# A change to a kernel

A Trainium2 kernel in raw Bass. Each change is traced through the code before it is run; then its result is given, and at the end why.

## The inputs

From the reference program:

~~~python
kernel_name = 'mk_vit_tower_d2_tok_img256_r4_19ad4b'
~~~

The reference program's inputs, by name, type and shape:

~~~text
x: float32 [2, 64, 64, 64]
L0_tok_conv1_w: float32 [16, 64]
L0_tok_conv1_b: float32 [16]
L0_tok_bn_gamma: float32 [16]
L0_tok_bn_beta: float32 [16]
L0_tok_bn_mean: float32 [16]
L0_tok_bn_var: float32 [16]
L0_tok_conv2_w: float32 [9, 16]
L0_tok_conv2_b: float32 [9]
L0_attn_Wq: float32 [64, 64]
L0_attn_bq: float32 [64]
L0_attn_Wk: float32 [64, 64]
L0_attn_bk: float32 [64]
L0_attn_Wv: float32 [64, 64]
L0_attn_bv: float32 [64]
L0_attn_beta: float32 [2]
L0_ffn_Wr: float32 [64, 8]
L0_ffn_W1s: float32 [64, 256]
L0_ffn_b1s: float32 [256]
L0_ffn_W2s: float32 [256, 64]
L0_ffn_b2s: float32 [64]
L0_ffn_W1p: float32 [8, 64, 256]
L0_ffn_b1p: float32 [8, 256]
L0_ffn_W2p: float32 [8, 256, 64]
L0_ffn_b2p: float32 [8, 64]
L1_attn_Wqkv: float32 [64, 192]
L1_attn_bqkv: float32 [192]
L1_ffn_ln1_w: float32 [64]
L1_ffn_ln2_w: float32 [64]
L1_ffn_wq: float32 [64, 64]
L1_ffn_wk: float32 [32, 64]
L1_ffn_wv: float32 [32, 64]
L1_ffn_wo: float32 [64, 64]
L1_ffn_router_w: float32 [8, 64]
L1_ffn_w1: float32 [8, 170, 64]
L1_ffn_w2: float32 [8, 64, 170]
L1_ffn_w3: float32 [8, 170, 64]
~~~

## The kernel

This version passes the check below. Parts that the changes do not touch are left out, as marked.

~~~python
from contextlib import ExitStack
import numpy as np
import concourse.bass as bass
from concourse import mybir
ALU = mybir.AluOpType
ACT = mybir.ActivationFunctionType
F32 = mybir.dt.float32
BF16 = mybir.dt.bfloat16
AX = mybir.AxisListType
P = 128
B = 2
C = 64
S = 64
N = C * S
NT = N // P
T = B * NT
QB = 512
NQ = N // QB
SUB = QB // P
# ... lines 20 to 24 left out
NH, NKV, HD = 4, 2, 16
ALPHA = float(np.float32(0.99))
NEG = -1e30
def stage_semaphores(nc, ctx, prefix):
    taken = []
    def zero():
        nc.clear_and_free_semaphores(taken)
        nc.all_engine_barrier()
    ctx.callback(zero)
    def sem(name):
        taken.append(nc.alloc_semaphore(prefix + name))
        return taken[-1]
    return sem
# ... lines 38 to 40 left out
    CH = B * N // QB
    with ExitStack() as ctx:
        sb = lambda n, s, d=F32: ctx.enter_context(nc.sbuf_tensor(n, s, d))
        ps = lambda n, s, d=F32: ctx.enter_context(nc.psum_tensor(n, s, d))
        sem = stage_semaphores(nc, ctx, "")
        rows = [sb(f"x_rows{i}", [P, B, NT, S + 2]) for i in range(3)]
        xc = sb("x_chan", [C, B * N])
# ... lines 48 to 58 left out
        zeroed = [sem(f"zeroed{i}") for i in range(3)]
# ... lines 60 to 66 left out
        half = CH // 2
# ... lines 68 to 95 left out
            def _(pe):
                pe.wait_ge(small_in, 64)
                for n in range(CH + 1):
                    if n < CH:
                        if n % half == 0:
                            pe.wait_ge(xc_in[n // half], 16)
                        if n >= 2:
                            pe.wait_ge(y_ready, n - 1)
                        pe.matmul(y_ps[n % 2][:, :], w1[:, :], xc[:, n * QB:(n + 1) * QB],
                                  start=True, stop=True).then_inc(y_mm, 1)
                    if n:
                        m = n - 1
                        if m >= 2:
                            pe.wait_ge(wd_ready, m - 1)
                        pe.wait_ge(y_ready, m + 1)
                        pe.matmul(wd_ps[m % 2][:, :], w2[:, :], y[:, m % 2, :],
                                  start=True, stop=True).then_inc(wd_mm, 1)
            @block.scalar
            def _(act):
                act.wait_ge(bn_ready, 1)
                act.activation(bn[:, 6:7], bn[:, 5:6], ACT.Sqrt).then_inc(bn_ready, 1)
                act.wait_ge(bn_ready, 5)
                for n in range(CH + 1):
                    if n < CH:
                        act.wait_ge(y_mm, n + 1)
                        if n >= 2:
                            act.wait_ge(wd_mm, n - 1)
                        act.activation(y[:, n % 2, :], y_ps[n % 2][:, :], ACT.Relu, bias=bn[:, 7:8],
                                       scale=bn[:, 6:7]).then_inc(y_ready, 1)
                    if n:
                        m = n - 1
                        act.wait_ge(wd_mm, m + 1)
                        act.activation(wd[:, m // half, (m % half) * QB:(m % half + 1) * QB], wd_ps[m % 2][:, :],
                                       ACT.Identity, bias=b2[:, 0:1]).then_inc(wd_ready, 1)
# ... lines 130 to 150 left out
            def _(pool):
                pool.memset(rows[2][:, :, :, :], 0.0).then_inc(zeroed[2], 1)
                taps(pool, g_step, prod_g, DVE_T, NT)
            @block.vector
            def _(dve):
                dve.memset(rows[1][:, :, :, 0:S + 2:S + 1], 0.0).then_inc(zeroed[1], 1)
                dve.memset(rows[0][:, :, :, :], 0.0).then_inc(zeroed[0], 1)
                dve.wait_ge(small_in, 64)
                dve.tensor_scalar(bn[:, 5:6], bn[:, 4:5], 1e-5, None, ALU.add).then_inc(bn_ready, 1)
                dve.wait_ge(bn_ready, 2)
                dve.reciprocal(bn[:, 5:6], bn[:, 6:7]).then_inc(bn_ready, 1)
                dve.wait_ge(bn_ready, 3)
                dve.tensor_tensor(bn[:, 6:7], bn[:, 5:6], bn[:, 1:2], ALU.mult)
                dve.tensor_tensor(bn[:, 7:8], bn[:, 0:1], bn[:, 3:4], ALU.subtract).then_inc(bn_ready, 1)
                dve.wait_ge(bn_ready, 4)
                dve.scalar_tensor_tensor(out=bn[:, 7:8], in0=bn[:, 7:8], scalar=bn[:, 6:7], in1=bn[:, 2:3],
                                         op0=ALU.mult, op1=ALU.add).then_inc(bn_ready, 1)
                taps(dve, v_step, prod_v, 0, DVE_T)
def norm_stage(nc, name, H, XT, ident, centred, eps, gain=None, U=None, paired=False, load=None):
    turns = U is None
    G = 16
    NG = T // G
    W = B * C if paired else C
    with ExitStack() as ctx:
        sb = lambda n, s, d=F32: ctx.enter_context(nc.sbuf_tensor(name + n, s, d))
        sem = stage_semaphores(nc, ctx, name)
        xc = sb("centred", [P, NG, G // 2, 2, C])
        sq = sb("squares", [P, 2, G // 2, 2, C])
        st = sb("stats", [P, 4, 2, G])
        tr_ps = [ctx.enter_context(nc.psum_tensor(f"{name}tr_ps{i}", [W, G * C // W // 4, QB], F32)) for i in range(2)]
        v_step, sq_ready, sd_ready = sem("v_step"), sem("sq_ready"), sem("sd_ready")
        xn_ready, transposed, xt_ready = sem("xn_ready"), sem("transposed"), sem("xt_ready")
        var_ready, xc_ready = sem("var_ready"), sem("xc_ready")
# ... lines 184 to 188 left out
        wide = lambda i, k: stat(i, k).unsqueeze(3).broadcast_to([P, G // 2, 2, C])
# ... lines 190 to 245 left out
            def _(pe):
                for g in range(NG if turns else 0):
                    pe.wait_ge(xn_ready, g + 1)
                    if g >= 2:
                        pe.wait_ge(xt_ready, g - 1)
                    for i in range(G * C // W):
                        if paired:
                            tile = xc[:, g, i, :, :].rearrange("p b c -> p (b c)")
                        else:
                            tile = xc[:, g, i // 2, i % 2, :]
                        mm = pe.transpose(tr_ps[g % 2][:, i // 4, (i % 4) * P:(i % 4 + 1) * P], tile, ident[:, :])
                    mm.then_inc(transposed, 1)
MAX_ROW = 32
BIAS_ROWS = MAX_ROW + 3
QUERY_PARTS, KEY_PARTS = (0, 0, 1, 0, 2, 1), (0, 1, 0, 2, 0, 1)
def attention0_steps():
    steps = [("k", c) for c in range(N // 1024)] + [("q", 0)]
# ... lines 263 to 297 left out
def attention0_stage(nc, t, H, XT, identb):
    steps = attention0_steps()
    blocks = B * NQ
    PROBS = 4
    setup = [s for s in steps if s[0] in "kqv"]
    with ExitStack() as ctx:
        sb = lambda n, s, d=F32: ctx.enter_context(nc.sbuf_tensor("at0_" + n, s, d))
        ps = lambda n, s, d=F32: ctx.enter_context(nc.psum_tensor("at0_" + n, s, d))
        sem = stage_semaphores(nc, ctx, "at0_")
# ... lines 307 to 315 left out
        bias, beta, bv = sb("bias", [P, 2]), sb("beta", [P, 1]), sb("bias_v", [P, C])
        probs = sb("probs", [P, PROBS, 2, QB])
# ... lines 318 to 322 left out
        rec, scaled = sb("rec", [P, SUB]), sb("scaled", [P, SUB, C])
        exp_ps = [ps(f"exp_ps{i}", [P, 2, QB]) for i in range(2)]
        max_ps = ps("max_ps", [P, 2, QB])
        o_ps = ps("o_ps", [P, QB])
        fin_ps = ps("fin_ps", [P, QB])
        w_in, table_in, rows_zero, nm_zero = sem("w_in"), sem("table_in"), sem("rows_zero"), sem("nm_zero")
# ... lines 329 to 335 left out
        o_copied, fin_mm, fin_read, fin_step = sem("o_copied"), sem("fin_mm"), sem("fin_read"), sem("fin_step")
        scratch = [nc.dram_tensor(f"at0_bias_part{i}", (P, P), BF16, kind="Internal").ap() for i in range(3)]
        turned = fin_ps[0:C + BIAS_ROWS, :].bitcast(BF16)
        fin = fin_ps[:, 0:SUB * (C + 1)].rearrange("p (s c) -> p s c", s=SUB)
        loads_w = 8
        half = lambda a, rows=C: slice(a * C, a * C + rows)
# ... lines 342 to 629 left out
    steps, units, slots_done, exp_done, tile_done = [], [], [], [], []
    pe = act = dve = pool = 0.0
    roped, rows_ready, closed_at = {}, {}, {}
    turned = pv = out = fin = 0
# ... lines 634 to 638 left out
    pv_end, out_end, rows, closed = {}, {}, 0, 0
# ... lines 640 to 699 left out
        at, _, kind = min((r for r in ready if r[0] <= soonest + 0.05), key=lambda r: r[1])
# ... lines 701 to 754 left out
def attention1_stage(nc, t, U, XT, ident, identb):
    steps = attention1_steps()
    blocks = len(BLOCK_ORDER)
    ROWS, M_PARTS, PROBS = 6 * HD, 3, 4
# ... lines 759 to 774 left out
    with ExitStack() as ctx:
        sb = lambda n, s, d=F32: ctx.enter_context(nc.sbuf_tensor("at1_" + n, s, d))
        ps = lambda n, s, d=F32: ctx.enter_context(nc.psum_tensor("at1_" + n, s, d))
        sem = stage_semaphores(nc, ctx, "at1_")
# ... lines 779 to 787 left out
        probs = sb("probs", [P, PROBS, 2, QB])
# ... lines 789 to 797 left out
        o_ps = ps("o_ps", [P, QB])
        w_in, filled, slot_mm, slot_done = sem("w_in"), sem("filled"), sem("slot_mm"), sem("slot_done")
# ... lines 800 to 802 left out
        pv_mm, o_copied = sem("pv_mm"), sem("o_copied")
        rec_ready, head_step, ones_in = sem("rec_ready"), sem("head_step"), sem("ones_in")
        half = lambda a: slice(a * C, (a + 1) * C)
        loads = [(w[half(0), :], t["at1_w"]), (w[half(1), :], t["at1_w"]), (cos[:, :, :], t["at1_cos"]),
                 (sin[:, :, :], t["at1_sin"]), (wo[:, :], t["at1_wo"]), (mask[:, :, :], t["causal_mask"])]
# ... lines 808 to 855 left out
        with nc.Block() as block:
            @block.sync
            def _(sp):
                for dst, src in loads:
                    sp.dma_start(dst, src).then_inc(w_in, 16)
                sp.dma_start(ones, t["at1_ones"].broadcast_to([M_PARTS, B * NKV * N])).then_inc(ones_in, 16)
                for g, (im, q) in enumerate(BLOCK_ORDER):
                    sp.wait_ge(nm_copied, g + 1)
                    for p in range(M_PARTS):
                        row = QT[ROWS + p:ROWS + p + 1, im, q, :, :].rearrange("p h (s t) -> p (h s) t", s=SUB)
                        sp.dma_start(row, nm_t[p * R:(p + 1) * R, :]).then_inc(rows_in, 16)
                sp.wait_ge(rows_in, 16 * M_PARTS * blocks)
# ... lines 868 to 950 left out
            def _(act):
                slot = units = 0
                act.wait_ge(filled, 2)
                for step, n, i in steps:
# ... lines 955 to 972 left out
                    elif step == "exp":
# ... lines 974 to 978 left out
                        act.activation(probs[:, units % PROBS, :, c0:QB], exp_ps[slot % 2][:, :, c0:QB], ACT.Exp,
                                       scale=HD ** -0.5).then_inc(slot_done, 1)
# ... lines 981 to 1064 left out
GATE_PARTS, BIAS_PARTS = (0, 0, 0, 1, 1, 2), (0, 1, 2, 0, 1, 0)
# ... lines 1066 to 1069 left out
    steps = [("logits", 0, 0)]
# ... lines 1071 to 1092 left out
class ExpertWeights:
    def __init__(self, nc, ctx, name, t, size, shared, gated):
        sb = lambda n, s, d=F32: ctx.enter_context(nc.sbuf_tensor(name + n, s, d))
        sem = stage_semaphores(nc, ctx, name + "load_")
# ... lines 1097 to 1102 left out
        self.tensors = wr, w1, w2, pick, rank, b1, b2
        self.router_in, self.w_in = sem("router_in"), sem("w_in")
        half = lambda a: slice(a * C, a * C + C)
# ... lines 1106 to 1111 left out
        self.loads = len(self.rest)
    def load(self, sp):
        for dst, src in self.router:
            sp.dma_start(dst, src).then_inc(self.router_in, 16)
        for dst, src in self.rest:
            sp.dma_start(dst, src).then_inc(self.w_in, 16)
def moe_stage(nc, name, H, XT, ident, identb, weights, size, shared, gated, denom_eps, residual=None, out=None):
    E = NE + shared
    NB = N // QB
# ... lines 1121 to 1124 left out
    parts = (0, 1, 2) if gated else GATE_PARTS
    GR = len(parts) * E
    GK = C
    steps = moe_steps(PER, shared)
    gates_to = lambda n: n // PER * (PER - shared) + max(n % PER - shared + 1, 0)
    with ExitStack() as ctx:
        sb = lambda n, s, d=F32: ctx.enter_context(nc.sbuf_tensor(name + n, s, d))
        ps = lambda n, s, d=F32: ctx.enter_context(nc.psum_tensor(name + n, s, d))
        sem = stage_semaphores(nc, ctx, name)
# ... lines 1134 to 1142 left out
        col = sb("cols", [P, 4, T])
        act_out = sb("act_out", [P, 2, B, QB]) if gated else None
        hid = sb("hidden", [P, HB, TPU, B, QB])
        o_sb = sb("o_sb", [P, QB])
        up = [ps(f"up{i}", [P, B, QB]) for i in range(2)]
        gate_ps = ps("gate_ps", [P, B, QB])
        o_ps = ps("o_ps", [P, QB])
        fin_ps = ps("fin_ps", [P, QB])
        router_in, w_in = weights.router_in, weights.w_in
# ... lines 1152 to 1155 left out
        cols_ready, turned, gate_in = sem("cols_ready"), sem("turned"), sem("gate_in")
# ... lines 1157 to 1159 left out
        o_copied, fin_mm, fin_read, mixed = sem("o_copied"), sem("fin_mm"), sem("fin_read"), sem("mixed")
        out_written = sem("out_written")
        half = lambda a, rows=C: slice(a * C, a * C + rows)
        fin = fin_ps[:, :].rearrange("p (s b c) -> p s b c", s=SUB, b=B)
        turned_ps = fin_ps[:, :].bitcast(BF16)
        by_tile = lambda x: x.rearrange("p (b t) c -> p t b c", b=B)
        first_ps, later_ps = (gate_ps[:, 0, :], gate_ps[:, 1, :]), (o_ps, fin_ps)
        late = [SUB + i * (NT - SUB) // LATE_LOGITS for i in range(LATE_LOGITS + 1)]
        def gating(eng, stepped, blocks):
# ... lines 1169 to 1176 left out
            def wide(a):
                return a.unsqueeze(2).broadcast_to([P, a.shape[1], NE])
# ... lines 1179 to 1182 left out
            for nb in blocks:
# ... lines 1184 to 1231 left out
                first = 0
# ... lines 1233 to 1238 left out
        with nc.Block() as block:
            @block.sync
            def _(sp):
                if not gated:
                    sp.wait_ge(b2_step, 5)
                    for a in range(2):
                        for i, part in enumerate(BIAS_PARTS):
                            sp.dma_start(b2_rows[a * C + i * E:a * C + (i + 1) * E, :],
                                         b2_part[part][:, :]).then_inc(b2_in, 16)
                if out is not None:
                    image = lambda x, b, nb: x[:, (b * NT + nb * SUB) * C:(b * NT + (nb + 1) * SUB) * C]
                    for nb in range(NB):
                        sp.wait_ge(mixed, 2 * (nb + 1))
                        for b in range(B):
                            sp.dma_start(image(out, b, nb), image(H[:, :, :].rearrange("p t f -> p (t f)"), b, nb)
                                         ).then_inc(out_written, 16)
                    sp.wait_ge(out_written, 16 * B * NB)
                sp.wait_ge(weights.router_in, 16 * 3)
            @block.tensor
            def _(pe):
                fins = turns = 0
                for step, n, i in steps:
                    nb, k = divmod(n, PER)
                    cols = slice(nb * QB, (nb + 1) * QB)
# ... lines 1263 to 1335 left out
            def _(act):
# ... lines 1337 to 1339 left out
                for step, n, i in steps:
                    k = n % PER
                    if step == "logits" and n in (0, LATE_LOGITS):
                        src, t0, t1 = (later_ps, SUB, NT) if n else (first_ps, 0, SUB)
                        act.wait_ge(logits_mm, n + 1)
                        for b in range(B):
                            act.activation(logits[:, B * t0:B * t1, :].rearrange("p (t b) e -> p b t e", b=B)[:, b],
                                           src[b][:, t0 * NE:t1 * NE].rearrange("p (t e) -> p t e", e=NE),
                                           ACT.Copy).then_inc(logits_in, 1)
                        if n == 0:
                            exponentials(slice(0, B * SUB), first_centred)
                            act.wait_ge(w_in, 16 * weights.loads)
                    elif step == "gate" and n == shared + 1:
                        exponentials(slice(B * SUB, T), rest_centred)
                    elif step == "up" and not gated:
# ... lines 1355 to 1357 left out
                        act.activation(hid[:, n % HB, i, :, :], up[i][:, :, :], ACT.Gelu,
                                       bias=b1[:, 2 * k + i:2 * k + i + 1]).then_inc(hid_ready, 1)
# ... lines 1360 to 1364 left out
                    elif step == "turn":
                        act.wait_ge(turned, n + 1)
                        act.activation(gate_t[:, n * QB:(n + 1) * QB], turned_ps[:, 0:QB], ACT.Copy).then_inc(gate_in, 1)
                    elif step == "out":
                        act.wait_ge(down_mm, (n + 1) * PER)
                        if n:
                            act.wait_ge(fin_mm, n)
                        act.activation(o_sb[:, :], o_ps[:, :], ACT.Copy).then_inc(o_copied, 1)
            @block.gpsimd
            def _(pool):
                pool.memset(gate_cols[:, :, :], 0.0).then_inc(cols_zero, 1)
                pool.memset(gate[:, :, :], 1.0).then_inc(cols_zero, 1)
                if residual is not None:
                    for nb in range(NB):
                        blk = slice(nb * SUB, (nb + 1) * SUB)
                        pool.wait_ge(mixed, 2 * nb + 1)
                        pool.tensor_tensor(by_tile(H[:, :, :])[:, blk], by_tile(H[:, :, :])[:, blk],
                                           by_tile(residual[:, :, :])[:, blk], ALU.add).then_inc(mixed, 1)
            @block.vector
            def _(dve):
                if not gated:
                    dve.wait_ge(w_in, 16 * weights.loads)
# ... lines 1387 to 1396 left out
                for step, n, i in steps:
# ... lines 1398 to 1403 left out
                    elif step == "up" and i == 1 and gated:
# ... lines 1405 to 1408 left out
                        dve.tensor_tensor(hid[:, n % HB, 0, :, :], act_out[:, n % 2, :, :], up[1][:, :, :],
                                          ALU.mult).then_inc(hid_ready, 1)
                    elif step == "gate":
# ... lines 1412 to 1415 left out
                        dve.tensor_tensor(tile, tile, gate_ps[:, :, :].unsqueeze(1).broadcast_to([P, TPU, B, QB]),
                                          ALU.mult).then_inc(weighted, 1)
# ... lines 1418 to 1421 left out
                    elif step == "fin":
                        blk = slice(n * SUB, (n + 1) * SUB)
                        dve.wait_ge(fin_mm, n + 1)
                        if residual is not None and n:
                            dve.wait_ge(mixed, 2 * n)
                        h = by_tile(H[:, :, :])[:, blk]
                        dve.tensor_tensor(h, h, fin, ALU.add).then_inc(fin_read, 1)
                        if residual is not None:
# ... lines 1430 to 1571 stand in the diff
        H = sb("H", [P, T, C])
        ident = sb("ident", [P, P])
        identb = sb("identb", [P, P], BF16)
        gains = sb("gains", [2 * C, 2])
        ident_in, gains_in, ident_cast = (
            ctx.enter_context(nc.semaphore(n)) for n in ("ident_in", "gains_in", "ident_cast"))
        with nc.Block() as block:
            @block.sync
            def _(sp):
                sp.dma_start(ident[:, :], t["ident"]).then_inc(ident_in, 16)
                for a in range(2):
                    sp.dma_start(gains[a * C:(a + 1) * C, :], t["gains"]).then_inc(gains_in, 16)
                sp.wait_ge(gains_in, 32)
            @block.vector
            def _(dve):
                dve.wait_ge(ident_in, 16)
                dve.tensor_copy(identb[:, :], ident[:, :]).then_inc(ident_cast, 1)
                dve.wait_ge(ident_cast, 1)
        involution_stage(nc, t, H)
        with ExitStack() as c2:
            XT = c2.enter_context(nc.sbuf_tensor("XT", [B * C, N], F32))
            norm_stage(nc, "ln1_", H, XT, ident, True, 1e-5, paired=True)
            attention0_stage(nc, t, H, XT, identb)
        with ExitStack() as c2:
            XT = c2.enter_context(nc.sbuf_tensor("XT2", [B * C, N], F32))
# ... lines 1597 to 1614 stand in the diff
            weights = ExpertWeights(nc, c2, "moe1_", t, F1, 0, True)
            norm_stage(nc, "rms2_", U, XT, ident, False, 1e-6, gain=gains[:, 1:2], paired=True, load=weights.load)
            moe_stage(nc, "moe1_", U, XT, ident, identb, weights, F1, 0, True, 1e-9, residual=H, out=out)
def bias_table():
    n = np.arange(N, dtype=np.float64)
    return np.stack([f(2 * np.pi * n / period) for period in (24.0, 720.0) for f in (np.cos, np.sin)]
                    ).astype(np.float32)
def key_bias_rows():
    table = bias_table()
    low_type = mybir.dt.np(BF16)
    parts, rest = [], table
    for _ in range(3):
        parts.append(rest.astype(low_type))
        rest = rest - parts[-1].astype(np.float32)
    rows = np.zeros((2, BIAS_ROWS, N), low_type)
    rows[:, 0:4 * len(KEY_PARTS)] = np.concatenate([parts[k] for k in KEY_PARTS])
    rows[0, MAX_ROW:MAX_ROW + 3] = 1
    tiles = rows.reshape(2, BIAS_ROWS, NT // 2, 2, P)
    out = np.zeros((2, C + BIAS_ROWS, NT // 2, P), low_type)
    out[:, 0:BIAS_ROWS], out[:, C:] = tiles[:, :, :, 0], tiles[:, :, :, 1]
# ... lines 1635 to 1645 stand in the diff
    return {"at1_cos": np.cos(angle), "at1_sin": np.sin(angle)}
def causal_masks():
    n = np.arange(P)
    after = (n[None, :] > n[:, None]) * np.float32(NEG)
    return np.stack([after, after.T], 1).astype(mybir.dt.np(BF16))
def output_rows(wo):
    a = np.zeros((NH, 32, NH, C + 1), np.float32)
# ... lines 1653 to 1671 left out
def layouts(i):
    f = lambda n: np.asarray(i[n])
    x = f("x")
    a = {
# ... lines 1676 to 1687 left out
        "at0_table": bias_table().reshape(P, -1),
        **key_bias_rows(),
        "rank": np.arange(NE, 0, -1, dtype=np.float32)[None],
        "moe0_router": f("L0_ffn_Wr"),
        "moe0_w1": joined_units(np.concatenate([f("L0_ffn_W1s")[None], f("L0_ffn_W1p")]).transpose(1, 0, 2)
                                ).reshape(C, -1, 2, P),
        "moe0_w2": unit_rows(np.concatenate([f("L0_ffn_W2s")[None], f("L0_ffn_W2p")])),
# ... lines 1695 to 1703 stand in the diff
        "at1_wo": output_rows(f("L1_ffn_wo")),
        **rotary_tables(),
        "causal_mask": causal_masks(),
        "at1_ones": np.ones((1, B * NKV * N), mybir.dt.np(BF16)),
        "moe1_router": f("L1_ffn_router_w").T,
        "moe1_w1": np.stack([joined_units(f(n).transpose(2, 0, 1)) for n in ("L1_ffn_w1", "L1_ffn_w3")], 2),
# ... lines 1710 to 1727 left out
~~~

## The check

Each version is built for the chip and then run in the instruction-level simulator with its race detector on. The run must end, and the outputs must be finite and agree with the reference within bounds. A version can fail by a data race, a semaphore race, a deadlock, NaN or inf, wrong values, a read of memory that it has not written, or a refusal by the build. The simulator fills memory that was never written with NaN and refuses most reads of bytes that still belong to an earlier tile.

## Change 1, to the kernel above

~~~diff
--- before.py
+++ after.py
@@ -1430,142 +1430,272 @@
                             dve.wait_ge(fin_read, n + 1)
                             dve.sem_inc(mixed, 1)
                 dve.wait_ge(fin_read, NB)
-def linear_attention_stage(nc, t, H, XT):
-    NBL = 2 * NQ
+class LinearWeights:
+    def __init__(self, nc, ctx, t):
+        sb = lambda n, s, d=F32: ctx.enter_context(nc.sbuf_tensor("lin_" + n, s, d))
+        sem = stage_semaphores(nc, ctx, "lin_load_")
+        wq, wk, wkv = sb("wq", [P, P]), sb("wk", [P, P]), sb("wkv", [P, 4 * C])
+        b_qk, b_kv = sb("b_qk", [P, 2]), sb("b_kv", [P, 4 * C])
+        decay, q_decay, k_decay = sb("decay", [P, 3 * P]), sb("q_decay", [P, 2 * P]), sb("k_decay", [P, 2])
+        self.tensors = wq, wk, wkv, b_qk, b_kv, decay, q_decay, k_decay
+        self.w_in = sem("w_in")
+        self.loads = [(wq[:, :], t["lin_wq"]), (wk[:, :], t["lin_wk"]), (wkv[:, :], t["lin_wkv"]), (b_qk[:, :], t["lin_b_qk"]),
+                      (b_kv[:, :], t["lin_b_kv"].broadcast_to([P, 4 * C])), (decay[:, :], t["lin_decay"]),
+                      (q_decay[:, :], t["lin_q_decay"].broadcast_to([P, 2 * P])), (k_decay[:, :], t["lin_k_decay"])]
+    def load(self, sp):
+        for dst, src in self.loads:
+            sp.dma_start(dst, src).then_inc(self.w_in, 16)
+def linear_attention_stage(nc, H, U, XT, ident, gain, weights):
+    L = 2 * P
+    CH = N // L
+    NB = CH // 2
+    BUFS = 3
+    ADD, CENTRE, FIRST, SCALE, SECOND, LAST, TURN = 3, 4, 5, 6, 7, 8, 9
+    steps = 2 * (NB - 1) + TURN + 1
     with ExitStack() as ctx:
         sb = lambda n, s, d=F32: ctx.enter_context(nc.sbuf_tensor("lin_" + n, s, d))
         ps = lambda n, s, d=F32: ctx.enter_context(nc.psum_tensor("lin_" + n, s, d))
         sem = stage_semaphores(nc, ctx, "lin_")
-        w = sb("w", [C, 3 * C])
-        b_qk = sb("b_qk", [P, 1])
-        b_kv = sb("b_kv", [P, 2 * C])
-        decay = sb("decay", [P, P])
-        q_decay = sb("q_decay", [C, P])
-        k_decay = sb("k_decay", [P, 1])
-        BUFS = 3
-        q_t, k_t, qd_t = (sb(n, [C, BUFS, QB]) for n in ("q_t", "k_t", "qd_t"))
-        kv = sb("kv", [P, BUFS, SUB, 2 * C])
-        kd = sb("kd", [P, 2, SUB, C])
-        pr = sb("probs", [P, 2, SUB, P])
-        state = sb("state", [C, B, NT + 1, C])
-        qk_ps, kv_ps = ps("qk_ps", [P, 2, QB]), ps("kv_ps", [P, 2, SUB, 2 * C])
-        sc_ps, st_ps, out_ps = ps("sc_ps", [P, SUB, P]), ps("st_ps", [C, SUB, C]), ps("out_ps", [P, SUB, C])
-        w_in, proj, q_ready, k_ready, kv_ready, kd_ready, qd_ready = (
-            sem(n) for n in ("w_in", "proj", "q_ready", "k_ready", "kv_ready", "kd_ready", "qd_ready"))
-        scored, pr_ready, st_mm, st_ready, out_mm, out_read, zeroed = (
-            sem(n) for n in ("scored", "pr_ready", "st_mm", "st_ready", "out_mm", "out_read", "zeroed"))
-        loads = [(w[:, :], t["lin_w"]), (b_qk[:, :], t["lin_b_qk"]), (b_kv[:, :], t["lin_b_kv"].broadcast_to([P, 2 * C])),
-                 (decay[:, :], t["lin_decay"]), (q_decay[:, :], t["lin_q_decay"].broadcast_to([C, P])),
-                 (k_decay[:, :], t["lin_k_decay"])]
-        first = lambda n: (n % B) * N + (n // B) * QB
+        wq, wk, wkv, b_qk, b_kv, decay, q_decay, k_decay = weights.tensors
+        b_q = sb("b_q", [P, 1])
+        q_t, k_t, qd_t = (sb(n, [P, BUFS, L]) for n in ("q_t", "k_t", "qd_t"))
+        kv = sb("kv", [P, BUFS, 2, 2, B, C])
+        kd = sb("kd", [P, 2, 2, B, C])
+        pr = sb("probs", [P, 2, B, 3 * P])
+        state = sb("state", [P, BUFS, P])
+        o_sb = sb("o_sb", [P, 2, L])
+        xc, xn = sb("centred", [P, 2, SUB, B, C]), sb("scaled", [P, 2, SUB, B, C])
+        sq = sb("squares", [P, 2, SUB, B, C])
+        st = sb("stats", [P, NB, 6, SUB, B])
+        qk_ps, kv_ps = ps("qk_ps", [P, 2, L]), ps("kv_ps", [P, 2, 2, B, C])
+        sc_ps, st_ps = ps("sc_ps", [P, B, QB]), ps("st_ps", [P, QB])
+        o_ps, fin_ps, tr_ps = ps("o_ps", [P, QB]), ps("fin_ps", [P, QB]), ps("tr_ps", [P, QB])
+        qk_mm, kv_mm, q_ready, k_ready, kv_ready = sem("qk_mm"), sem("kv_mm"), sem("q_ready"), sem("k_ready"), sem("kv_ready")
+        kd_ready, qd_ready, scored, pr_ready = sem("kd_ready"), sem("qd_ready"), sem("scored"), sem("pr_ready")
+        st_mm, st_ready, zeroed, b_ready = sem("st_mm"), sem("st_ready"), sem("zeroed"), sem("b_ready")
+        out_mm, o_copied, fin_mm, added = sem("out_mm"), sem("o_copied"), sem("fin_mm"), sem("added")
+        summed, mean_ready, xc_ready, sq_ready = sem("summed"), sem("mean_ready"), sem("xc_ready"), sem("sq_ready")
+        var_ready, sd_ready, rec_ready, u_ready = sem("var_ready"), sem("sd_ready"), sem("rec_ready"), sem("u_ready")
+        sq2_ready, ms_ready, rms_ready, rec2_ready = sem("sq2_ready"), sem("ms_ready"), sem("rms_ready"), sem("rec2_ready")
+        xn_ready, turned, xt_ready, var_sum, ms_sum = sem("xn_ready"), sem("turned"), sem("xt_ready"), sem("var_sum"), sem("ms_sum")
+        half = lambda a: slice(a * C, (a + 1) * C)
+        cols = lambda kt: slice(0, L) if kt == 0 else slice(L, L + P)
+        by_tile = lambda x: x[:, :, :].rearrange("p (b t) c -> p t b c", b=B)
+        wide = lambda j, i: st[:, j, i, :, :].unsqueeze(3).broadcast_to([P, SUB, B, C])
+        def block_at(n, stage):
+            j, odd = divmod(n - stage, 2)
+            return j if not odd and 0 <= j < NB else None
         with nc.Block() as block:
             @block.sync
             def _(sp):
-                for dst, src in loads:
-                    sp.dma_start(dst, src).then_inc(w_in, 16)
+                sp.wait_ge(weights.w_in, 16 * len(weights.loads))
             @block.tensor
             def _(pe):
-                pe.wait_ge(w_in, 16 * len(loads))
-                for n in range(NBL + 2):
-                    if n < NBL:
-                        if n >= 2:
-                            pe.wait_ge(q_ready, n - 1)
-                            pe.wait_ge(k_ready, n - 1)
-                            pe.wait_ge(kv_ready, n - 1)
-                        x = XT[:, first(n):first(n) + QB]
-                        pe.matmul(qk_ps[:, n % 2, :], w[:, 0:2 * C], x, start=True, stop=True)
-                        for i in range(SUB):
-                            mm = pe.matmul(kv_ps[:, n % 2, i, :], x[:, i * P:(i + 1) * P], w[:, C:3 * C],
-                                           start=True, stop=True)
-                        mm.then_inc(proj, 1)
-                    if 1 <= n <= NBL:
-                        m = n - 1
+                pe.wait_ge(weights.w_in, 16 * len(weights.loads))
+                for n in range(steps):
+                    if n < CH:
+                        x = XT[:, n * L:(n + 1) * L]
+                        if n:
+                            pe.wait_ge(q_ready, n)
+                            pe.wait_ge(k_ready, n)
+                        pe.matmul(qk_ps[:, 0, :], wq[:, :], x, start=True, stop=True)
+                        pe.matmul(qk_ps[:, 1, :], wk[:, :], x, start=True, stop=True).then_inc(qk_mm, 1)
+                        if n:
+                            pe.wait_ge(kv_ready, n)
+                        for i in range(2):
+                            mm = pe.matmul(kv_ps[:, i, :, :, :].rearrange("p k b c -> p (k b c)"), x[:, i * P:(i + 1) * P],
+                                           wkv[:, :], start=True, stop=True)
+                        mm.then_inc(kv_mm, 1)
+                    m = n - 1
+                    if 0 <= m < CH:
                         pe.wait_ge(q_ready, m + 1)
                         pe.wait_ge(k_ready, m + 1)
                         if m:
                             pe.wait_ge(pr_ready, m)
-                            pe.wait_ge(st_ready, m)
-                        for i in range(SUB):
-                            mm = pe.matmul(sc_ps[:, i, :], k_t[:, m % BUFS, i * P:(i + 1) * P],
-                                           q_t[:, m % BUFS, i * P:(i + 1) * P], start=True, stop=True)
+                        for kt in range(2):
+                            for a in range(B):
+                                mm = pe.matmul(sc_ps[:, a, cols(kt)], k_t[half(a), m % BUFS, kt * P:(kt + 1) * P],
+                                               q_t[half(a), m % BUFS, kt * P:L], start=True, stop=True)
                         mm.then_inc(scored, 1)
                         pe.wait_ge(kd_ready, m + 1)
-                        for i in range(SUB):
-                            mm = pe.matmul(st_ps[:, i, :], kd[:, m % 2, i, :], kv[:, m % BUFS, i, C:2 * C],
-                                           start=True, stop=True)
+                        pe.wait_ge(kv_ready, m + 1)
+                        if m:
+                            pe.wait_ge(st_ready, m)
+                        for i in range(2):
+                            mm = pe.matmul(st_ps[:, 0:P], kd[:, m % 2, i, :, :].rearrange("p b c -> p (b c)"),
+                                           kv[:, m % BUFS, i, 1, :, :].rearrange("p b c -> p (b c)"), start=(i == 0),
+                                           stop=(i == 1))
                         mm.then_inc(st_mm, 1)
-                    if n >= 2:
-                        m = n - 2
+                    m = n - 2
+                    if 0 <= m < CH:
                         pe.wait_ge(pr_ready, m + 1)
-                        pe.wait_ge(st_ready, m + 1)
                         pe.wait_ge(qd_ready, m + 1)
                         if m:
-                            pe.wait_ge(out_read, m)
+                            pe.wait_ge(st_ready, m)
+                            pe.wait_ge(o_copied, m)
+                            pe.matmul(o_ps[:, 0:L], state[:, m % BUFS, :], qd_t[:, m % BUFS, :], start=True, stop=False)
+                        for kt in range(2):
+                            for a in range(B):
+                                mm = pe.matmul(o_ps[half(a), kt * P:L], kv[:, m % BUFS, kt, 1, a, :], pr[:, m % 2, a, cols(kt)],
+                                               start=(m == 0 and kt == 0), stop=(kt == 1))
+                        mm.then_inc(out_mm, 1)
+                    m = n - ADD
+                    if 0 <= m < CH:
+                        pe.wait_ge(o_copied, m + 1)
+                        if m:
+                            pe.wait_ge(added, m)
+                        for i in range(2):
+                            mm = pe.transpose(fin_ps[:, i * P:(i + 1) * P], o_sb[:, m % 2, i * P:(i + 1) * P], ident[:, :])
+                        mm.then_inc(fin_mm, 1)
+                    j = block_at(n, TURN)
+                    if j is not None:
+                        pe.wait_ge(xn_ready, j + 1)
+                        if j:
+                            pe.wait_ge(xt_ready, j)
                         for i in range(SUB):
-                            pe.matmul(out_ps[:, i, :], pr[:, m % 2, i, :], kv[:, m % BUFS, i, C:2 * C],
-                                      start=True, stop=False)
-                            mm = pe.matmul(out_ps[:, i, :], qd_t[:, m % BUFS, i * P:(i + 1) * P],
-                                           state[:, m % B, (m // B) * SUB + i, :], start=False, stop=True)
-                        mm.then_inc(out_mm, 1)
+                            mm = pe.transpose(tr_ps[:, i * P:(i + 1) * P], xn[:, j % 2, i, :, :].rearrange("p b c -> p (b c)"),
+                                              ident[:, :])
+                        mm.then_inc(turned, 1)
             @block.scalar
             def _(act):
-                act.wait_ge(w_in, 16 * len(loads))
-                for n in range(NBL):
-                    act.wait_ge(proj, n + 1)
-                    if n >= BUFS:
-                        act.wait_ge(scored, n - BUFS + 1)
-                    act.wait_ge(q_ready, n + 1)
-                    act.activation(k_t[:, n % BUFS, :], qk_ps[C:2 * C, n % 2, :], ACT.Identity,
-                                   bias=b_qk[C:2 * C, :]).then_inc(k_ready, 1)
-                    act.wait_ge(kv_ready, n + 1)
-                    if n >= 2:
-                        act.wait_ge(st_mm, n - 1)
-                    act.activation(kd[:, n % 2, :, :], kv[:, n % BUFS, :, 0:C], ACT.Copy,
-                                   scale=k_decay[:, 0:1]).then_inc(kd_ready, 1)
+                act.wait_ge(weights.w_in, 16 * len(weights.loads))
+                act.activation(b_q[:, :], b_qk[:, 0:1], ACT.Copy, scale=C ** -0.5).then_inc(b_ready, 1)
+                act.wait_ge(b_ready, 1)
+                for n in range(steps):
+                    if n < CH:
+                        act.wait_ge(qk_mm, n + 1)
+                        if n >= BUFS:
+                            act.wait_ge(scored, n - BUFS + 1)
+                            act.wait_ge(qd_ready, n - BUFS + 1)
+                        act.activation(q_t[:, n % BUFS, :], qk_ps[:, 0, :], ACT.Identity, bias=b_q[:, :],
+                                       scale=C ** -0.5).then_inc(q_ready, 1)
+                        act.activation(k_t[:, n % BUFS, :], qk_ps[:, 1, :], ACT.Identity, bias=b_qk[:, 1:2]).then_inc(k_ready, 1)
+                    j = block_at(n, FIRST)
+                    if j is not None:
+                        act.wait_ge(xc_ready, j + 1)
+                        if j:
+                            act.wait_ge(var_sum, j)
+                        act.activation(sq[:, 0, :, :, :], xc[:, j % 2, :, :, :], ACT.Square).then_inc(sq_ready, 1)
+                        act.wait_ge(var_ready, j + 1)
+                        act.activation(st[:, j, 2, :, :], st[:, j, 1, :, :], ACT.Sqrt).then_inc(sd_ready, 1)
+                    j = block_at(n, SECOND)
+                    if j is not None:
+                        act.wait_ge(u_ready, j + 1)
+                        if j:
+                            act.wait_ge(ms_sum, j)
+                        act.activation(sq[:, 1, :, :, :], by_tile(U)[:, j * SUB:(j + 1) * SUB], ACT.Square).then_inc(sq2_ready, 1)
+                        act.wait_ge(ms_ready, j + 1)
+                        act.activation(st[:, j, 4, :, :], st[:, j, 3, :, :], ACT.Sqrt).then_inc(rms_ready, 1)
+                    m = n - 2
+                    if 0 <= m < CH:
+                        act.wait_ge(out_mm, m + 1)
+                        if m >= 2:
+                            act.wait_ge(fin_mm, m - 1)
+                        act.activation(o_sb[:, m % 2, :], o_ps[:, 0:L], ACT.Copy).then_inc(o_copied, 1)
+                    j = block_at(n, TURN)
+                    if j is not None:
+                        act.wait_ge(turned, j + 1)
+                        act.activation(XT[:, j * QB:(j + 1) * QB], tr_ps[:, :], ACT.Copy, scale=gain).then_inc(xt_ready, 1)
+            @block.gpsimd
+            def _(pool):
+                pool.wait_ge(weights.w_in, 16 * len(weights.loads))
+                for n in range(steps):
+                    if n < CH:
+                        pool.wait_ge(q_ready, n + 1)
+                        if n >= BUFS:
+                            pool.wait_ge(out_mm, n - BUFS + 1)
+                        pool.tensor_tensor(qd_t[:, n % BUFS, :], q_t[:, n % BUFS, :], q_decay[:, :], ALU.mult).then_inc(qd_ready, 1)
+                        pool.wait_ge(kv_ready, n + 1)
+                        if n >= 2:
+                            pool.wait_ge(st_mm, n - 1)
+                        pool.tensor_tensor(kd[:, n % 2, :, :, :].rearrange("p i b c -> p i (b c)"),
+                                           kv[:, n % BUFS, :, 0, :, :].rearrange("p i b c -> p i (b c)"),
+                                           k_decay[:, :].unsqueeze(2).broadcast_to([P, 2, B * C]), ALU.mult).then_inc(kd_ready, 1)
+                    j = block_at(n, CENTRE)
+                    if j is not None:
+                        rows = slice(j * SUB, (j + 1) * SUB)
+                        pool.wait_ge(mean_ready, j + 1)
+                        if j >= 2:
+                            pool.wait_ge(u_ready, j - 1)
+                        pool.tensor_tensor(xc[:, j % 2, :, :, :], by_tile(H)[:, rows], wide(j, 0), ALU.add).then_inc(xc_ready, 1)
+                    j = block_at(n, SCALE)
+                    if j is not None:
+                        rows = slice(j * SUB, (j + 1) * SUB)
+                        pool.wait_ge(rec_ready, j + 1)
+                        pool.wait_ge(xc_ready, j + 1)
+                        pool.tensor_tensor(by_tile(U)[:, rows], xc[:, j % 2, :, :, :], wide(j, 2), ALU.mult).then_inc(u_ready, 1)
+                    j = block_at(n, LAST)
+                    if j is not None:
+                        rows = slice(j * SUB, (j + 1) * SUB)
+                        pool.wait_ge(rec2_ready, j + 1)
+                        pool.wait_ge(u_ready, j + 1)
+                        if j >= 2:
+                            pool.wait_ge(turned, j - 1)
+                        pool.tensor_tensor(xn[:, j % 2, :, :, :], by_tile(U)[:, rows], wide(j, 4), ALU.mult).then_inc(xn_ready, 1)
             @block.vector
             def _(dve):
-                dve.memset(state[:, :, 0, :], 0.0).then_inc(zeroed, 1)
+                dve.memset(state[:, :, :], 0.0).then_inc(zeroed, 1)
                 dve.wait_ge(zeroed, 1)
-                dve.wait_ge(w_in, 16 * len(loads))
-                for n in range(NBL + 2):
-                    if n < NBL:
-                        dve.wait_ge(proj, n + 1)
+                dve.wait_ge(weights.w_in, 16 * len(weights.loads))
+                for n in range(steps):
+                    if n < CH:
+                        dve.wait_ge(kv_mm, n + 1)
                         if n >= BUFS:
                             dve.wait_ge(out_mm, n - BUFS + 1)
-                        dve.tensor_scalar(q_t[:, n % BUFS, :], qk_ps[0:C, n % 2, :], b_qk[0:C, :], C ** -0.5, ALU.add,
-                                          ALU.mult).then_inc(q_ready, 1)
-                        dve.tensor_tensor(kv[:, n % BUFS, :, :], kv_ps[:, n % 2, :, :],
-                                          b_kv[:, :].unsqueeze(1).broadcast_to([P, SUB, 2 * C]),
-                                          ALU.add).then_inc(kv_ready, 1)
-                        dve.wait_ge(q_ready, n + 1)
-                        dve.tensor_tensor(qd_t[:, n % BUFS, :].rearrange("c (i q) -> c i q", i=SUB),
-                                          q_t[:, n % BUFS, :].rearrange("c (i q) -> c i q", i=SUB),
-                                          q_decay[:, :].unsqueeze(1).broadcast_to([C, SUB, P]),
-                                          ALU.mult).then_inc(qd_ready, 1)
-                    if 1 <= n <= NBL:
-                        m = n - 1
+                            dve.wait_ge(st_mm, n - BUFS + 1)
+                            dve.wait_ge(kd_ready, n - BUFS + 1)
+                        dve.tensor_tensor(kv[:, n % BUFS, :, :, :, :].rearrange("p i k b c -> p i (k b c)"),
+                                          kv_ps[:, :, :, :, :].rearrange("p i k b c -> p i (k b c)"),
+                                          b_kv[:, :].unsqueeze(1).broadcast_to([P, 2, 4 * C]), ALU.add).then_inc(kv_ready, 1)
+                    m = n - 1
+                    if 0 <= m < CH:
                         dve.wait_ge(scored, m + 1)
                         if m >= 2:
                             dve.wait_ge(out_mm, m - 1)
-                        dve.tensor_tensor(pr[:, m % 2, :, :], sc_ps[:, :, :],
-                                          decay[:, :].unsqueeze(1).broadcast_to([P, SUB, P]),
-                                          ALU.mult).then_inc(pr_ready, 1)
+                        dve.tensor_tensor(pr[:, m % 2, :, :], sc_ps[:, :, 0:3 * P],
+                                          decay[:, :].unsqueeze(1).broadcast_to([P, B, 3 * P]), ALU.mult).then_inc(pr_ready, 1)
                         dve.wait_ge(st_mm, m + 1)
-                        for i in range(SUB):
-                            c = (m // B) * SUB + i
-                            ins = dve.scalar_tensor_tensor(out=state[:, m % B, c + 1, :], in0=state[:, m % B, c, :],
-                                                           scalar=float(ALPHA ** P), in1=st_ps[:, i, :],
-                                                           op0=ALU.mult, op1=ALU.add)
-                            if i < SUB - 1:
-                                ins.then_inc(zeroed, 1)
-                                dve.wait_ge(zeroed, m * (SUB - 1) + i + 2)
+                        if m:
+                            dve.wait_ge(st_ready, m)
+                            dve.wait_ge(out_mm, m - 1)
+                        for a in range(B):
+                            ins = dve.scalar_tensor_tensor(out=state[half(a), (m + 1) % BUFS, half(a)],
+                                                           in0=state[half(a), m % BUFS, half(a)], scalar=float(ALPHA ** L),
+                                                           in1=st_ps[half(a), half(a)], op0=ALU.mult, op1=ALU.add)
                         ins.then_inc(st_ready, 1)
-                    if n >= 2:
-                        m = n - 2
-                        dve.wait_ge(out_mm, m + 1)
-                        tile = first(m) // P
-                        dve.tensor_tensor(H[:, tile:tile + SUB, :], H[:, tile:tile + SUB, :], out_ps[:, :, :],
-                                          ALU.add).then_inc(out_read, 1)
+                    m = n - ADD
+                    if 0 <= m < CH:
+                        dve.wait_ge(fin_mm, m + 1)
+                        h = by_tile(H)[:, 2 * m:2 * m + 2]
+                        dve.tensor_tensor(h, h, fin_ps[:, 0:L].rearrange("p (i b c) -> p i b c", i=2, b=B), ALU.add).then_inc(added, 1)
+                    j = block_at(n, CENTRE)
+                    if j is not None:
+                        dve.wait_ge(added, 2 * j + 2)
+                        dve.tensor_reduce(st[:, j, 5, :, :], by_tile(H)[:, j * SUB:(j + 1) * SUB], AX.X, ALU.add).then_inc(summed, 1)
+                        dve.wait_ge(summed, j + 1)
+                        dve.tensor_scalar(st[:, j, 0, :, :], st[:, j, 5, :, :], -1.0 / C, None, ALU.mult).then_inc(mean_ready, 1)
+                    j = block_at(n, FIRST)
+                    if j is not None:
+                        dve.wait_ge(sq_ready, j + 1)
+                        dve.tensor_reduce(st[:, j, 5, :, :], sq[:, 0, :, :, :], AX.X, ALU.add).then_inc(var_sum, 1)
+                        dve.wait_ge(var_sum, j + 1)
+                        dve.tensor_scalar(st[:, j, 1, :, :], st[:, j, 5, :, :], 1.0 / C, 1e-5, ALU.mult,
+                                          ALU.add).then_inc(var_ready, 1)
+                    j = block_at(n, SCALE)
+                    if j is not None:
+                        dve.wait_ge(sd_ready, j + 1)
+                        dve.reciprocal(st[:, j, 2, :, :], st[:, j, 2, :, :]).then_inc(rec_ready, 1)
+                    j = block_at(n, SECOND)
+                    if j is not None:
+                        dve.wait_ge(sq2_ready, j + 1)
+                        dve.tensor_reduce(st[:, j, 5, :, :], sq[:, 1, :, :, :], AX.X, ALU.add).then_inc(ms_sum, 1)
+                        dve.wait_ge(ms_sum, j + 1)
+                        dve.tensor_scalar(st[:, j, 3, :, :], st[:, j, 5, :, :], 1.0 / C, 1e-6, ALU.mult,
+                                          ALU.add).then_inc(ms_ready, 1)
+                    j = block_at(n, LAST)
+                    if j is not None:
+                        dve.wait_ge(rms_ready, j + 1)
+                        dve.reciprocal(st[:, j, 4, :, :], st[:, j, 4, :, :]).then_inc(rec2_ready, 1)
 def tower(nc, t, out):
     with ExitStack() as ctx:
         sb = lambda n, s, d=F32: ctx.enter_context(nc.sbuf_tensor(n, s, d))
@@ -1597,18 +1727,16 @@
             weights = ExpertWeights(nc, c2, "moe0_", t, F0, 1, False)
             norm_stage(nc, "ln2_", H, XT, ident, True, 1e-5, paired=True, load=weights.load)
             moe_stage(nc, "moe0_", H, XT, ident, identb, weights, F0, 1, False, 0.0)
-        with ExitStack() as c2:
-            XT = c2.enter_context(nc.sbuf_tensor("XT3", [C, T * P], F32))
-            norm_stage(nc, "ln3_", H, XT, ident, True, 1e-5)
-            linear_attention_stage(nc, t, H, XT)
         final_stages(nc, t, H, ident, identb, gains, out)
 def final_stages(nc, t, H, ident, identb, gains, out):
     with ExitStack() as ctx:
         U = ctx.enter_context(nc.sbuf_tensor("U", [P, T, C], F32))
-        norm_stage(nc, "ln4_", H, None, ident, True, 1e-5, U=U)
         with ExitStack() as c2:
-            XT = c2.enter_context(nc.sbuf_tensor("XT4", [B * C, N], F32))
-            norm_stage(nc, "rms1_", U, XT, ident, False, 1e-6, gain=gains[:, 0:1], paired=True)
+            XT = c2.enter_context(nc.sbuf_tensor("XT3", [B * C, N], F32))
+            with ExitStack() as c3:
+                weights = LinearWeights(nc, c3, t)
+                norm_stage(nc, "ln3_", H, XT, ident, True, 1e-5, paired=True, load=weights.load)
+                linear_attention_stage(nc, H, U, XT, ident, gains[:, 0:1], weights)
             attention1_stage(nc, t, U, XT, ident, identb)
         with ExitStack() as c2:
             XT = c2.enter_context(nc.sbuf_tensor("XT5", [B * C, N], F32))
@@ -1635,11 +1763,18 @@
     out = out.reshape(2, C + BIAS_ROWS, N // 2)
     return {"at0_k_exp_rows": out[0], "at0_k_max_rows": out[1]}
 def decay_tables():
-    n = np.arange(P, dtype=np.float64)
-    between = n[None, :] - n[:, None]
-    return {"lin_decay": np.where(between >= 0, ALPHA ** np.maximum(between, 0), 0.0).astype(np.float32),
-            "lin_q_decay": (ALPHA ** (n + 1)).astype(np.float32)[None],
-            "lin_k_decay": (ALPHA ** (P - 1 - n)).astype(np.float32)[:, None]}
+    n, q = np.arange(P, dtype=np.float64), np.arange(2 * P, dtype=np.float64)
+    between = q[None, :] - n[:, None]
+    decay = np.where(between >= 0, ALPHA ** np.maximum(between, 0), 0.0)
+    return {"lin_decay": np.concatenate([decay, decay[:, :P]], 1).astype(np.float32),
+            "lin_q_decay": (ALPHA ** (q + 1)).astype(np.float32)[None],
+            "lin_k_decay": (ALPHA ** (2 * P - 1 - q)).astype(np.float32).reshape(2, P).T}
+def for_both_images(*parts):
+    a = np.zeros((B, C, len(parts), B, C), np.float32)
+    for i, w in enumerate(parts):
+        for b in range(B):
+            a[b, :, i, b, :] = w
+    return a.reshape(B * C, len(parts) * B * C)
 def rotary_tables():
     inv = 1.0 / 10000.0 ** (np.arange(0, HD, 2, dtype=np.float32) / HD)
     angle = np.outer(np.arange(N, dtype=np.float32), inv).reshape(NT, P, HD // 2).transpose(1, 0, 2)
@@ -1695,9 +1830,11 @@
         "moe0_pick": gate_picks(F0, 1),
         "moe0_b1": np.concatenate([f("L0_ffn_b1s")[None], f("L0_ffn_b1p")]).reshape(-1, P).T,
         "moe0_b2": np.concatenate([f("L0_ffn_b2p"), f("L0_ffn_b2s")[None]]),
-        "lin_w": f("L1_attn_Wqkv"),
-        "lin_b_qk": f("L1_attn_bqkv")[:2 * C, None],
-        "lin_b_kv": f("L1_attn_bqkv")[None, C:],
+        "lin_wq": for_both_images(f("L1_attn_Wqkv")[:, :C]),
+        "lin_wk": for_both_images(f("L1_attn_Wqkv")[:, C:2 * C]),
+        "lin_wkv": for_both_images(f("L1_attn_Wqkv")[:, C:2 * C], f("L1_attn_Wqkv")[:, 2 * C:]),
+        "lin_b_qk": np.tile(f("L1_attn_bqkv")[:2 * C].reshape(2, C).T, (B, 1)),
+        "lin_b_kv": np.repeat(f("L1_attn_bqkv")[C:].reshape(2, 1, C), B, 1).reshape(1, -1),
         **decay_tables(),
         "gains": np.stack([f("L1_ffn_ln1_w"), f("L1_ffn_ln2_w")], 1),
         "at1_w": np.concatenate([f("L1_ffn_wq"), f("L1_ffn_wk"), f("L1_ffn_wv")]).T,
~~~

### Trace

1. Hunks, in order.
 - The linear stage is replaced by `LinearWeights` (8 SBUF tables, semaphore `w_in`) and a new stage. That stage works both images together in 256-token chunks and folds in ln4 and rms1. It uses new SBUF rings, 7 PSUM tensors and about 34 semaphores.
 - `tower` loses its ln3 and linear block.
 - `final_stages` drops ln4 and rms1, and allocates `XT3` as [128, 4096].
 - `decay_tables` has new shapes, and `for_both_images` is added.
 - `layouts` holds the new `lin_*` arrays.

2. Constants. L=256, CH=16, NB=8 and steps=2·7+9+1=24, so n runs 0..23. TURN of j=7 falls at n=23, LAST at 22 and CENTRE at 18. `added` for chunk 15 also falls at n=18, so every stage gets its last trip.

3. PSUM space. `qk_ps` is 2·256·4=2 KiB, `kv_ps` 2 KiB and `sc_ps` 4 KiB. `st_ps`, `o_ps`, `fin_ps` and `tr_ps` are 2 KiB each. The total is exactly 16 KiB, eight banks. ln3's `tr_ps` sits in norm_stage's own ExitStack and is gone by then. SBUF: H, U and XT take 48 KiB, the tables under 6 KiB and the rings about 40 KiB, far below the limit.

4. Are the tables written before they are read? `weights.load` goes to norm_stage just as for moe0, issuing 8 DMAs of 16. Tensor, scalar and gpsimd each begin with a wait for `16 * len(weights.loads)`=128, and vector has it after its memset of `state`: the full total, so no partial count can satisfy it. `b_q` is written by ACT, then `act.wait_ge(b_ready, 1)`. Closed.

5. Arithmetic of the tables.
 - `wq` is block diagonal [(b c),(b c)], which suits paired XT. `wkv` columns run (k/v, b, c), matching `kv_ps`' last axes; `b_kv` is (2,1,64) repeated to (2,2,64), the same order.
 - q becomes s·q+s·b, equal to the old (q+b)·s.
 - The decay array is [128,256] joined with its first 128 columns. For kt=1, key 128+n against query 128+q has the same difference, so columns 256:384 are right.
 - A key of the previous chunk needs ALPHA^(q+256-k), which is ALPHA^(q+1) times ALPHA^(255-k). State decay ALPHA**L agrees. Values hold.

6. Score matmuls: do two row tiles meet in one bank? K=64 at partitions 0 and 64 makes two row tiles. a=0 writes `sc_ps[:,0,...]` and a=1 `sc_ps[:,1,...]`, each a 2 KiB bank of its own. kt=1 restarts in the bank, but the Trainium skill's PSUM page says a start clears bits and not data, and neither piece accumulates. DVE reads 0:384, all written. Closed.

7. Does `o_ps` accumulate properly? For m=0, kt=0 starts on partitions 0–63 and then 64–127, each over all 256 columns; kt=1 adds on 128:256. The PSUM page gives the cleared region as bank times the quadrants written, so a=1's start leaves quadrants 0 and 1 alone. For m≥1 the state matmul starts on all 128 partitions and columns 0:256, and the four others add. Columns 0:128 never receive a stop of their own, but the page reports that the stop flag has no observable effect on hardware. ACT reads after `out_mm`, which is attached to the last matmul.

8. State. The memset zeroes all three slots, so off-diagonal blocks stay 0. m=0 reads slot 0 (zero) and writes slot 1. m=2 writes slot 0. m=3 writes slot 1, whose PE reader was chunk 1; `dve.wait_ge(out_mm, m - 1)`=2 covers it. DVE's read of the previous state is guarded by `st_ready` ≥ m. Only a=1 carries the increment; the skill names VectorE a strict FIFO. `st_ps` is the sole PSUM input, and all operands of a=1 start at partition 64. Closed.

9. Other rings, at n=3.
 - `q_t`/`k_t` slot 0 waits `scored`≥1 and `qd_ready`≥1, its readers of chunk 0.
 - `qd_t` waits `out_mm`≥1.
 - `kv` slot 0 waits `out_mm`, `st_mm` and `kd_ready` ≥1.
 - `kd` waits `st_mm`≥2, which includes chunk 1.
 - `pr` at m=2 waits `out_mm`≥1.
 - `o_sb` at m=2 waits `fin_mm`≥1.

 Single PSUM buffers: qk waits `q_ready` and `k_ready`, kv `kv_ready`, sc `pr_ready`, st `st_ready`, o `o_copied`, fin `added`, tr `xt_ready`. Each wait names the reader's increment, so no bank is shared in time.

10. Can the engines lock? Take odd n=11. PE does qk/kv(11), scores/st(10), out(9), fin(8), TURN j=1.
 - scores(10) needs q, k and `pr_ready` from step 10 or earlier; st(10) needs pool's kd(10). out(9) and fin(8) need `o_copied` for chunk 8, ACT step 10.
 - ACT at 11 does q/k, FIRST j=3, SECOND j=2, o(9), TURN. FIRST blocks on `var_ready`, given by DVE in its step 11 after kv(11), pr(10), state(10) and added(8). Those need PE's step 11, which needs no ACT operation from step 11.
 - SECOND follows FIRST on both ACT and DVE, so the orders match.
 - TURN needs pool's LAST j=1 of step 10, which needs DVE's step 10 reciprocal and ACT's SECOND of step 9.

 Even n=10: pool CENTRE j=3 needs `mean_ready`, after DVE `added`≥8 in the same step, from PE fin(7). All backward or in order; no cycle.

11. Norm data.
 - `st[:,j,5]` is reused three times by DVE. Between uses runs mean_ready → xc_ready → sq_ready, and later var_ready → sd_ready → rec_ready → u_ready → sq2_ready, so the rewrite is ordered.
 - `xc` slot at j=2 waits `u_ready`≥1. ACT's Square of block 0 precedes that through sq_ready, var_sum, var_ready, sd_ready and rec_ready.
 - `sq` halves wait `var_sum` and `ms_sum`; `xn` waits `turned`≥j-1.
 - Pool's own reads of `xc` and U carry waits on `xc_ready` and `u_ready`.

 Formulas: mean negated and added, eps 1e-5, then 1e-6 without centring, and the gain on XT partitions. These match the removed calls.

12. XT is overwritten while it is still input? TURN j writes columns of chunks 2j and 2j+1 at n=2j+9; PE read them by n=2j+1. `turned` comes from a later PE instruction and PE matmuls complete in order, so ACT's wait covers it. Later chunk reads lie in other columns.

13. H and U by block: DVE adds chunk 2j+2 while pool reads block j. The tiles differ, though the strided views interleave by image. The passing final store also reads one H block by DMA without holding DVE's next strided block, so exact overlap is what counts there.

14. Legality. GpSimd operands are all SBUF (q_t, q_decay, qd_t, kv, k_decay, kd, st, H, U, xc, xn). Each VectorE instruction has at most one PSUM input. fp32 is written throughout. Semaphores each have one incrementing engine, except `w_in`, which is waited only at its total. The removed `t` argument and old table names have no printed user left.

15. Forecast. Nothing found fails. The riskiest access is ACT's in-place write of XT, closed by `act.wait_ge(turned, j + 1)`. The residual doubt is the `o_ps` group that mixes a full-width start with half-partition additions, and the left-out part of norm_stage. A pass is expected.

Verdict before the run: it passes the check (chance of passing: 87 in 100).

### Result

The version passed the check. It also gave the right result on a Trainium2 chip.

## Why change 1 passed

A near version deadlocked:

~~~text
DeadlockException: Deadlock detected!
simulate(): machine quiescent with 17 timeline(s) still parked — deadlock:
  Core 0: PL waits for DVE, DVE waits for PL.
  Core 0: PL is stuck at I-11878 (EventSemaphore, just before kernel.py:1620): lin_mean_ready (Sem122) is 2 and must be >= 3. DVE I-12127 (TensorScalarPtr, kernel.py:1678) would add 1, but comes 1 instruction after I-12125, where DVE is stuck; 5 more instructions would add to it.
  Core 0: DVE is stuck at I-12125 (TensorReduce, kernel.py:1676): lin_xn_ready (Sem133)
~~~

From that version to this one (the hunks that bear on the fault; 3 others are left out):

~~~diff
--- before.py
+++ after.py
@@ -1467,5 +1467,5 @@
         xc, xn = sb("centred", [P, 2, SUB, B, C]), sb("scaled", [P, 2, SUB, B, C])
         sq = sb("squares", [P, 2, SUB, B, C])
-        st = sb("stats", [P, 2, 6, SUB, B])
+        st = sb("stats", [P, NB, 6, SUB, B])
         qk_ps, kv_ps = ps("qk_ps", [P, 2, L]), ps("kv_ps", [P, 2, 2, B, C])
         sc_ps, st_ps = ps("sc_ps", [P, B, QB]), ps("st_ps", [P, QB])
@@ -1672,31 +1672,29 @@
                     if j is not None:
                         dve.wait_ge(added, 2 * j + 2)
-                        if j >= 2:
-                            dve.wait_ge(xn_ready, j - 1)
-                        dve.tensor_reduce(st[:, j % 2, 5, :, :], by_tile(H)[:, j * SUB:(j + 1) * SUB], AX.X, ALU.add).then_inc(summed, 1)
+                        dve.tensor_reduce(st[:, j, 5, :, :], by_tile(H)[:, j * SUB:(j + 1) * SUB], AX.X, ALU.add).then_inc(summed, 1)
                         dve.wait_ge(summed, j + 1)
-                        dve.tensor_scalar(st[:, j % 2, 0, :, :], st[:, j % 2, 5, :, :], -1.0 / C, None, ALU.mult).then_inc(mean_ready, 1)
+                        dve.tensor_scalar(st[:, j, 0, :, :], st[:, j, 5, :, :], -1.0 / C, None, ALU.mult).then_inc(mean_ready, 1)
                     j = block_at(n, FIRST)
                     if j is not None:
                         dve.wait_ge(sq_ready, j + 1)
-                        dve.tensor_reduce(st[:, j % 2, 5, :, :], sq[:, 0, :, :, :], AX.X, ALU.add).then_inc(var_sum, 1)
+                        dve.tensor_reduce(st[:, j, 5, :, :], sq[:, 0, :, :, :], AX.X, ALU.add).then_inc(var_sum, 1)
                         dve.wait_ge(var_sum, j + 1)
-                        dve.tensor_scalar(st[:, j % 2, 1, :, :], st[:, j % 2, 5, :, :], 1.0 / C, 1e-5, ALU.mult,
+                        dve.tensor_scalar(st[:, j, 1, :, :], st[:, j, 5, :, :], 1.0 / C, 1e-5, ALU.mult,
                                           ALU.add).then_inc(var_ready, 1)
                     j = block_at(n, SCALE)
                     if j is not None:
                         dve.wait_ge(sd_ready, j + 1)
-                        dve.reciprocal(st[:, j % 2, 2, :, :], st[:, j % 2, 2, :, :]).then_inc(rec_ready, 1)
+                        dve.reciprocal(st[:, j, 2, :, :], st[:, j, 2, :, :]).then_inc(rec_ready, 1)
                     j = block_at(n, SECOND)
                     if j is not None:
                         dve.wait_ge(sq2_ready, j + 1)
-                        dve.tensor_reduce(st[:, j % 2, 5, :, :], sq[:, 1, :, :, :], AX.X, ALU.add).then_inc(ms_sum, 1)
+                        dve.tensor_reduce(st[:, j, 5, :, :], sq[:, 1, :, :, :], AX.X, ALU.add).then_inc(ms_sum, 1)
                         dve.wait_ge(ms_sum, j + 1)
-                        dve.tensor_scalar(st[:, j % 2, 3, :, :], st[:, j % 2, 5, :, :], 1.0 / C, 1e-6, ALU.mult,
+                        dve.tensor_scalar(st[:, j, 3, :, :], st[:, j, 5, :, :], 1.0 / C, 1e-6, ALU.mult,
                                           ALU.add).then_inc(ms_ready, 1)
                     j = block_at(n, LAST)
                     if j is not None:
                         dve.wait_ge(rms_ready, j + 1)
-                        dve.reciprocal(st[:, j % 2, 4, :, :], st[:, j % 2, 4, :, :]).then_inc(rec2_ready, 1)
+                        dve.reciprocal(st[:, j, 4, :, :], st[:, j, 4, :, :]).then_inc(rec2_ready, 1)
 def tower(nc, t, out):
     with ExitStack() as ctx:
~~~

It could most easily have broken at the stats buffer, between CENTRE of block j and LAST of block j-2. The near version kept two slots, `st = sb("stats", [P, 2, 6, SUB, B])`, so DVE guarded reuse with `dve.wait_ge(xn_ready, j - 1)` before the CENTRE reduction.

At n=8 that means j=2 for CENTRE and j=0 for LAST. Pool runs CENTRE before LAST in the step and waits for `mean_ready` ≥ 3. DVE would supply it just after I-12125, but there waits for `xn_ready`, by the printed line ≥ 1. Pool gives that only in LAST j=0, behind its own blocked wait. LAST j=0 also needs DVE's `rec2_ready`, which stands after CENTRE in DVE's order. The message names this pair: I-11878 on Pool, I-12125 on DVE.

In the passing version `[P, NB, 6, SUB, B]` gives each of 8 blocks its own slot, 1536 bytes per partition instead of 384. No block reuses another's statistics, so the wait is gone and no hazard replaces it. CENTRE j=2 then needs only `added` ≥ 6, whose last increment (chunk 5) DVE makes earlier in step 8. The deciding rule comes from code and message: an in-order engine must not wait for what its peer issues behind a wait for a later instruction of that engine.

The trace in hindsight. Step 10 decided it: it ran the even step n=10 and found that Pool's CENTRE j=3 depends only on DVE's `added` ≥ 8 and earlier work, the very edge that closed into a cycle in the near version. It did not remark that the NB slots in `st` are what make a reuse wait unnecessary; step 11 checks only slot 5 within one block. Step 4 rests partly on left-out lines of norm_stage for the call of `load`, and step 13 leans on precedent in the passing kernel. The simulator pass and the right result on the chip settle, for these runs, the doubts of step 15 about `o_ps` and norm_stage.

To carry over. When a software-pipelined stage reuses a small ring, check that the release wait does not need work which the releasing engine issues, in the same step, behind its own wait for a later instruction of the waiting engine; here one slot per block removed that wait.
